# A change to a kernel

A Trainium2 kernel in raw Bass. Each change is traced through the code before it is run; then its result is given, and at the end why.

## The kernel

This version passes the check below. Parts that the changes do not touch are left out, as marked.

~~~python
from contextlib import ExitStack
import numpy as np
import concourse.bass as bass
from concourse import mybir
F32 = mybir.dt.float32
F32R = mybir.dt.float32r
U32 = mybir.dt.uint32
BF16 = mybir.dt.bfloat16
I32 = mybir.dt.int32
ALU = mybir.AluOpType
ACT = mybir.ActivationFunctionType
AX = mybir.AxisListType
B, T, D = 32, 56, 128
S = 1500
NH, HD = 16, 8
NKV = 4
N = B * T
TP = 2 * T
NT = N // TP
# ... lines 20 to 23 left out
HQ = NH * T
NP = B // 2
HALF = HQ // 2
GH = 4
NG = NH // GH
# ... lines 29 to 31 left out
E, F, TOPK = 8, 512, 2
CAP = max(1, int(1.25 * N / E))
SLOTS = E * CAP
NQ = SLOTS // TP
# ... lines 36 to 41 stand in the diff
VW = HD + 1
VROW = NH * VW + 14
NGRP = 4
BARRED = 1024
# ... lines 46 to 52 left out
W_COLS = [("qk", D + NKV * HD), ("v", NKV * HD), ("proj", D), ("xq", D), ("xqp", D), ("xk", D),
          ("xv", D), ("out", D), ("gate", D), ("gamma", 1), ("beta", 1), ("b_out", D), ("b_gate", D),
          ("router", E), ("b_router", E)]
C_COLS = [("ident", 128), ("causal", T), ("mask8", NH // 2), ("mask16", NH), ("mask4", GH), ("cosq", T), ("sinq", T),
          ("cosa", HD), ("sina", HD), ("before", TP), ("ones", TP), ("iota", E), ("slot", E),
          ("edge", NQ + 1), ("within", TP), ("high", TOPK * NT), ("low", TOPK * NT)]
def columns(cols):
    at, out = 0, {}
# ... lines 61 to 65 left out
C_AT, C_N = columns(C_COLS)
def strided(ap, dims, off=0):
    return bass.AP(ap.tensor, ap.offset + off, [list(ap.ap[0])] + [list(d) for d in dims])
# ... lines 69 to 71 left out
class Own:
    def __init__(self, eng, sem):
        self.eng, self.sem, self.n = eng, sem, 0
    def mark(self, ins):
        ins.then_inc(self.sem, 1)
        self.n += 1
    def settle(self):
        self.eng.wait_ge(self.sem, self.n)
    def link(self, ins):
        self.mark(ins)
        self.settle()
# ... lines 83 to 85 left out
    def sb(self, name, shape, dt=F32):
        return self.ctx.enter_context(self.nc.sbuf_tensor(name, shape, dt))
    def sem(self, name):
        return self.ctx.enter_context(self.nc.semaphore(name))
def layernorm_dve(own, rows, src, dst, stats, mv, rstd, std_wanted, std_done, signal=None):
    for t in range(NT):
        own.mark(own.eng.bn_stats(stats[0:rows, t, :], src[0:rows, t, :]))
    own.settle()
    for t in range(NT):
        own.mark(own.eng.bn_aggr(mv[0:rows, t, :], stats[0:rows, t, :]))
    own.settle()
    own.eng.tensor_scalar(rstd[0:rows, 0, :], mv[0:rows, :, 1], EPS_LN, None, ALU.add).then_inc(std_wanted, 1)
    own.eng.wait_ge(std_done[0], std_done[1])
    own.link(own.eng.reciprocal(rstd[0:rows, 1, :], rstd[0:rows, 0, :]))
    for t in range(NT):
        ins = own.eng.tensor_scalar(dst[0:rows, t, :], src[0:rows, t, :], mv[0:rows, t, 0:1],
                                    rstd[0:rows, 1, t:t + 1], ALU.subtract, ALU.mult)
        if signal is None:
            own.mark(ins)
        else:
            ins.then_inc(signal, 1)
    if signal is None:
        own.settle()
# ... lines 109 to 112 left out
def variance(dve, at, n):
# ... lines 114 to 116 left out
    dve.tensor_tensor(d, stats[:, :, 1], stats[:, :, 4], ALU.subtract).then_inc(at["var_made"], 1)
    positive(dve, at["rstd_made"], RSTD_STEPS * n)
    dve.tensor_tensor(v, stats[:, :, 2], stats[:, :, 5], ALU.add).then_inc(at["var_made"], 1)
    dve.wait_ge(at["var_made"], done + 2)
    dve.scalar_tensor_tensor(out=d, in0=d, scalar=float(D // 4), in1=d, op0=ALU.mult, op1=ALU.mult)\
       .then_inc(at["var_made"], 1)
    dve.wait_ge(at["var_made"], done + 3)
    dve.scalar_tensor_tensor(out=v, in0=v, scalar=float(D * EPS_LN), in1=d, op0=ALU.add, op1=ALU.add)\
       .then_inc(at["var_made"], 1)
def inverse_deviation(pool, at, n):
    scaled, v, mean, rstd, shift = (at[m][:] for m in ("scaled", "square", "mean", "rstd", "shift"))
    share, minus_half = (at["whole"][:, m, :] for m in range(2))
    pool.wait_ge(at["var_made"], VAR_STEPS * (n + 1))
    steps = ((scaled, v, share, ALU.mult), (rstd, scaled, minus_half, ALU.pow),
             (mean, at["stats"][:, :, 1], at["stats"][:, :, 4], ALU.add),
             (mean, mean, minus_half, ALU.mult), (shift, mean, rstd, ALU.mult))
    for step, (out, in0, in1, op) in enumerate(steps):
# ... lines 134 to 144 left out
def self_attention(nc, psum, wt, ct, x1, xq_split, start, tables, ins):
# ... lines 146 to 148 left out
    C = lambda n: ct[:, C_AT[n][0]:C_AT[n][1]]
    ident = C("ident")
    NQK = D + NKV * HD
    NHK = NH + NKV
# ... lines 153 to 155 left out
    with ExitStack() as ctx:
        k = Core(nc, ctx)
        xT = k.sb("a_xT", [128, N])
        xr = k.sb("a_xr", [TP, NT, D])
# ... lines 160 to 167 left out
        qbd = k.sb("a_qbd", [128, 2, 2, NH // 2, T])
# ... lines 169 to 171 left out
        rden = k.sb("a_rden", [TP, 2, 2 * GH * NKV])
        y = k.sb("a_y", [TP, 2, GT, D])
        yT = k.sb("a_yT", [128, GN])
        res = k.sb("a_res", [TP, GT, D])
        xn = k.sb("a_xn", [TP, GT, D])
# ... lines 177 to 202 left out
        turned, y_made, yT_made, yT_out, pr_made = (k.sem("a_turned"), k.sem("a_y_made"), k.sem("a_yT_made"),
# ... lines 204 to 215 left out
        heads = lambda a, g: flat(a, g).rearrange("p (h d) -> p h d", d=HD)
        group = lambda g: slice(g * GN, (g + 1) * GN)
# ... lines 218 to 246 left out
        def _(pe):
# ... lines 248 to 309 left out
            def turn_out(g):
                pe.wait_ge(o_out, GT * (g + 1))
                pick = strided(ident, [[32, NKV], [1, VW]])
                for i in range(GT):
                    for l in range(GH):
                        at = (GH * (i % 2) + l) * LANE
                        mm = pe.matmul(psum[0:TP, 6 + i // 2, at:at + LANE], oAll[:, g % 2, l, i * TP:(i + 1) * TP],
                                       pick, start=True, stop=True)
                    if i % 2:
                        mm.then_inc(turned, 1)
# ... lines 320 to 393 left out
        def _(act):
# ... lines 395 to 413 left out
            def exponential(n):
# ... lines 415 to 417 left out
                act.activation(prob[:, n % 3, :].rearrange("p (a c) -> p a c", a=2),
                               psum[:, 2 * (n % 2):2 * (n % 2) + 2, 0:HALF], ACT.Exp,
                               scale=HD ** -0.5).then_inc(e_made, 1)
            def attended(m):
                act.wait_ge(o_made, m + 1)
                g, i = divmod(m, GT)
                if g >= 2 and i == 0:
                    act.wait_ge(turned, 2 * (g - 1))
# ... lines 426 to 457 left out
            act.copy(cr[:], ct[:, C_AT["ident"][0]:C_AT["causal"][1]]).then_inc(rounded, 1)
# ... lines 459 to 462 left out
            for n in range(25):
# ... lines 464 to 473 left out
                if n == 7:
                    act.copy(noder[:].rearrange("p (c h t) -> p c h t", c=BQ, h=NH),
                             strided(node32[:], [[T, BQ], [0, NH], [1, T]])).then_inc(table_made, 1)
# ... lines 477 to 489 left out
        def _(dve):
            own = Own(dve, own_v)
            own.link(dve.memset(vx[:], 0.0))
            dve.memset(vx[:, :, :, HD:HD + 1], 1.0).then_inc(vx_ready, 1)
# ... lines 494 to 501 left out
            def squares(g):
                dve.wait_ge(sq_out, g + 1)
                dve.tensor_reduce(nrm[:, 0, g, :], heads(sq, g), AX.X, ALU.add).then_inc(nrm_in, 1)
# ... lines 505 to 513 left out
            def unit(g):
                own.settle()
                dve.tensor_tensor(heads(t1, g % 2), heads(t1, g % 2), strided(nrm[:, 0, g, :], [[1, GT * NHK], [0, HD]]),
                                  ALU.mult).then_inc(qn_made, 1)
# ... lines 518 to 522 left out
            def normalise(g):
                for a in range(2):
                    dve.wait_ge(turned, 2 * g + a + 1)
# ... lines 526 to 534 left out
            def first_norm(g):
# ... lines 536 to 539 left out
                dve.tensor_tensor(res[:], psum[0:TP, 6, 0:GT * D].rearrange("p (t d) -> p t d", t=GT), xr[:, tiles, :],
                                  ALU.add).then_inc(res_made, 1)
# ... lines 542 to 551 left out
                for i in range(GT):
                    dve.tensor_scalar(x1[:, GT * g + i, :], res[:, i, :], mv[:, i, 0:1], dev[:, g % 2, i:i + 1],
                                      ALU.subtract, ALU.mult).then_inc(x1_made, 1)
            def rotate_queries(g):
                for m, (tab, bank) in enumerate((("cosq", 7), ("sinq", 6))):
# ... lines 557 to 559 left out
                    dve.tensor_tensor(q_ab[:, m, :].rearrange("p (b q) -> p b q", q=T),
                                      psum[:, bank, 0:GN].rearrange("p (b q) -> p b q", q=T),
                                      strided(C(tab), [[0, 2 * GT], [1, T]]), ALU.mult).then_inc(q_rot, 1)
# ... lines 563 to 565 left out
                dve.tensor_tensor(q_sum[:, g % 2, :], q_ab[:, 0, :], q_ab[:, 1, :], ALU.add).then_inc(q_summed, 1)
# ... lines 567 to 615 left out
        def _(pool):
            pool.memset(start["vx"][:], 1.0)
            for m, value in enumerate((1.0 / D, -0.5)):
                pool.memset(start["whole"][:, m, :], value).then_inc(whole_made, 1)
# ... lines 620 to 647 left out
            for n in range(NP):
# ... lines 649 to 654 left out
                pool.tensor_tensor(qbd[:, n % 2, :, :, :],
                                   strided(qT[:, g % 2, at:at + TP], [[T, 2], [0, NH // 2], [1, T]]),
                                   strided(C("mask8"), [[0, 2], [1, NH // 2], [0, T]]), ALU.mult).then_inc(spread, 1)
# ... lines 658 to 669 left out
def cross_attention(nc, psum, wt, ct, xq_split, tables, o_dram, start, ctx_in):
    hat_dram, node_dram = tables
    C = lambda n: ct[:, C_AT[n][0]:C_AT[n][1]]
    ident = C("ident")
    NVG = NH // VH
    OC = VH * T
    with ExitStack() as ctx:
# ... lines 677 to 736 left out
        def _(sp):
# ... lines 738 to 758 left out
            def stack_keys(i, n, g):
# ... lines 760 to 762 left out
                for row, part in ((0, khi), (1, khi), (2, klo)):
                    sp.dma_start(stack[32 * row:32 * row + 32, n % 2, g, :].bitcast(F32),
                                 part[32 * g:32 * g + 32, n % 2, :].bitcast(F32)).then_inc(stack_got[n % 2], 16)
# ... lines 766 to 794 left out
        def _(pe):
# ... lines 796 to 843 left out
            def vals(i, n, r):
                if r == 2:
                    pe.wait_ge(m_made, seq(i, n) + 1)
                elif not isinstance(i, int) or n + 1 < B:
                    pe.wait_ge(k_crossed, NB * (seq(i, n) + 1) + r + 1)
                elif r == 1:
                    pe.wait_ge(v_out, NB * seq(i, n) + 1)
                for c in range(PIECE):
                    at = (PIECE * r + c) * CH
                    mm = pe.matmul(psum[0:CH, BX, c * D:(c + 1) * D], xT[:, n % 2, at:at + CH], W("xv"),
# ... lines 854 to 865 left out
            def period(i, p):
                for c in range(NC):
# ... lines 868 to 879 left out
                    if c == 6 and live(i, p + 1):
                        pe.wait_ge(g_max, seq(i, p + 1) + 1)
                        pe.wait_ge(v_out, NB * seq(i, p + 1) + 2)
                        pe.transpose(psum[0:NMX, BX, 0:128], mx1[:], ident).then_inc(gT_made, 1)
# ... lines 884 to 892 left out
        def _(act):
# ... lines 894 to 906 left out
            def period(i, p):
                for c in range(NC):
# ... lines 909 to 915 left out
                    if c in VALUES_AT and live(i, p + 1):
# ... lines 917 to 920 left out
                        act.copy(vx[:, n % 2, PIECE * r:PIECE * (r + 1), 0:NH * VW]
                                 .rearrange("p c (h d) -> p c h d", h=NH)[:, :, :, 0:HD],
                                 psum[0:CH, BX, 0:512].rearrange("p (c h d) -> p c h d", c=PIECE, h=NH))\
# ... lines 924 to 940 left out
        def _(dve):
            partner = [f // HD * HD + (f % HD + HD // 2) % HD for f in range(32)]
            def reduce(i, n, j):
# ... lines 944 to 947 left out
                dve.tensor_reduce(mx[:, m, r:r + 1], psum[:, BK + (seq(0, n) * NU + j) % 2, 0:KB], AX.X, ALU.max)\
                   .then_inc(g_red, 1)
            def rotate(i, n, r):
# ... lines 951 to 953 left out
                dve.tensor_tensor(t[:, 0, :], psum[:, BX, 0:KB], rope[:, 0, :], ALU.mult).then_inc(k_rot, 1)
# ... lines 955 to 961 left out
            def negate(i, n):
                dve.wait_ge(gT_made, seq(i, n) + 1)
                positive(dve, m_got[(n - 1) % 2], 16 * QC * (pair(i, n - 1) + 1))
                dve.tensor_scalar(mneg[:], psum[0:NMX, BX, 0:128], -1.0, None, ALU.mult)\
                   .then_inc(m_made, 1)
            STATS_AT = (5, 6, 7, 9, 10, 11)
            def period(i, p):
                for c in range(NC):
# ... lines 970 to 975 left out
                    if c == 4 and live(i, p + 1):
                        dve.wait_ge(g_red, NU * (seq(i, p + 1) + 1))
                        dve.tensor_reduce(mx1[:], mx[:], AX.X, ALU.max).then_inc(g_max, 1)
# ... lines 979 to 987 left out
        def _(pool):
            mask4 = C("mask4")
            def spread_max(i, n):
                positive(pool, g_made, NU * (seq(i, n) - 1))
                at = seq(i, n) * T
                pool.tensor_tensor(qmax[:, n % 2, :, :], strided(qh[:, bass.ds(at, T)].bitcast(F32), [[0, NH], [1, T]]),
                                   strided(C("mask16"), [[1, NH], [0, T]]), ALU.mult).then_inc(qm_made, 1)
            def spread(i, n, j):
# ... lines 996 to 998 left out
                pool.tensor_tensor(qstack[0:96, n % 2, j, :, :].rearrange("p g (h q) -> p g h q", h=GH),
                                   strided(qs[:, n % 2, :, :], [[T, NG], [0, GH], [1, T]]),
                                   strided(mask4[0:96], [[0, NG], [1, GH], [0, T]]), ALU.mult).then_inc(qk_made, 1)
            def add_turned(i, n, r):
                t = kt[:, r, :, :]
                pool.wait_ge(k_crossed, NB * seq(i, n) + r + 1)
                pool.tensor_tensor(t[:, 1, :], t[:, 1, :], tab[:, 1, r * KB:(r + 1) * KB], ALU.mult)\
                    .then_inc(k_turned, 1)
                pool.wait_ge(k_turned, NB * seq(i, n) + r + 1)
                pool.tensor_tensor(t[:, 0, :], t[:, 0, :], t[:, 1, :], ALU.add).then_inc(k_sum, 1)
            def low_keys(i, n, r):
                cols = slice(r * KB, (r + 1) * KB)
                pool.wait_ge(k_hi, NB * seq(i, n) + r + 1)
                pool.tensor_tensor(klo[:, n % 2, cols], kt[:, r, 0, :], khi[:, n % 2, cols].bitcast(F32),
                                   ALU.subtract).then_inc(k_split, 1)
# ... lines 1014 to 1029 left out
                    add_turned(i, p + 2, 2)
                    low_keys(i, p + 2, 1)
                if live(i, p + 3):
                    spread_max(i, p + 3)
# ... lines 1034 to 1040 stand in the diff
    ident = C("ident")
    OC = VH * T
    SEG = N // 4
    with ExitStack() as ctx:
        k = Core(nc, ctx)
        o = k.sb("c_o", [128, NT, 2 * VH, TP])
        att = k.sb("c_att", [TP, NT, D])
        gated = k.sb("c_gated", [TP, NT, D])
# ... lines 1049 to 1055 stand in the diff
        rt = k.sb("c_rt", [TP, 8, NT, E])
        col = k.sb("c_col", [TP, 2, NT])
        top = k.sb("c_top", [TP, NT, 8])
        topi = k.sb("c_topi", [TP, NT, 8], U32)
        topf = k.sb("c_topf", [TP, NT, 8])
        rowf = k.sb("c_rowf", [TP, TOPK, NT])
        block_of = k.sb("c_block_of", [TP, TOPK * NT])
        within = k.sb("c_within", [TP, TOPK * NT])
        parts = k.sb("c_parts", [TP, TOPK * NT, 2 * NQ], BF16)
# ... lines 1065 to 1071 stand in the diff
        b1s = k.sb("c_b1", [128, E, FT])
        b2s = k.sb("c_b2", [128, E])
        hid = k.sb("c_hid", [128, 2, FT, CAP])
        xb = k.sb("c_xb", [TP, NQ, D])
        xbT = k.sb("c_xbT", [128, SLOTS])
        obT = k.sb("c_obT", [128, SLOTS])
        picked = o[0:TP].rearrange("p b c t -> p (b c t)")[:, 0:TOPK * NT * D]\
                        .rearrange("p (n t d) -> p n t d", n=TOPK, t=NT)
        y = att
        rest = TOPK * NT * D
# ... lines 1082 to 1087 stand in the diff
        own_v = k.sem("c_own_v")
        oT_made, att_out, aT_made, aT_out, w_made, a_out, cT_made, cT_out, g_made, g_out, sig_out = (
            k.sem("c_oT_made"), k.sem("c_att_out"), k.sem("c_aT_made"), k.sem("c_aT_out"), k.sem("c_w_made"),
            k.sem("c_a_out"), k.sem("c_cT_made"), k.sem("c_cT_out"), k.sem("c_g_made"), k.sem("c_g_out"),
# ... lines 1092 to 1095 left out
        e_in, e_out, sel_made, p_made, hot_made = (
            k.sem("c_e_in"), k.sem("c_e_out"), k.sem("c_sel"), k.sem("c_p_made"), k.sem("c_hot"))
        cleared, zeroed, kept = k.sem("c_cleared"), k.sem("c_zeroed"), k.sem("c_kept")
        queued = [k.sem(f"c_queued_{n}") for n in range(NQ // 4)]
        bT_made, bT_out, h_made, h_out, z_made, z_out = (k.sem("c_bT_made"), k.sem("c_bT_out"), k.sem("c_h_made"),
                                                         k.sem("c_h_out"), k.sem("c_z_made"), k.sem("c_z_out"))
        zT_made, zT_out = k.sem("c_zT_made"), k.sem("c_zT_out")
        less_made = k.sem("c_less_made")
        placed, found_made, index_made, shifted = (k.sem("c_placed"), k.sem("c_found_made"), k.sem("c_index_made"),
# ... lines 1105 to 1107 left out
        weights_made, second_weighted = k.sem("c_weights_made"), k.sem("c_second_weighted")
        block = ctx.enter_context(nc.Block())
        @block.sync
        def _(sp):
# ... lines 1112 to 1115 left out
            for n in range(TOPK):
                sp.dma_start(made_rows[:, n], xb[:, 0:NT, :]).then_inc(zeroed, 16)
            sp.dma_start(w1s[:], w1).then_inc(got_f, 16)
            sp.dma_start(w2s[:], w2).then_inc(got_f, 16)
            sp.dma_start(b1s[:], b1).then_inc(got_f, 16)
# ... lines 1121 to 1127 stand in the diff
                    sp.dma_start(picked[:, c, 4 * n:4 * n + 4, :], made_rows[:, c, 4 * n:4 * n + 4, :])\
                      .then_inc(got[n], 16)
            out_rows = out.rearrange("(t p) d -> p t d", p=TP)
            for n in range(4):
                sp.wait_ge(fin, 4 * n + 4)
                sp.dma_start(out_rows[:, 4 * n:4 * n + 4, :], gated[:, 4 * n:4 * n + 4, :]).then_inc(stored, 16)
            sp.wait_ge(zeroed, 16 * TOPK)
            sp.wait_ge(stored, 64)
        @block.gpsimd
# ... lines 1137 to 1149 stand in the diff
                for j in range(2 * n, 2 * n + 2):
                    pool.indirect_dma_start(
# ... lines 1152 to 1157 stand in the diff
                pe.wait_ge(waited, t + 1)
                mm = pe.transpose(psum[:, bank + t // 4, (t % 4) * TP:(t % 4 + 1) * TP], src[:, t, :],
                                  ident[0:rows, 0:rows])
                if t % 4 == 3:
                    mm.then_inc(made, 1)
        def product(pe, made, ready, src, weights, bank):
            for t in range(NT):
                if t % 4 == 0:
                    pe.wait_ge(ready, t // 4 + 1)
                mm = pe.matmul(psum[0:TP, bank + t // 4, (t % 4) * D:(t % 4 + 1) * D], src[:, t * TP:(t + 1) * TP],
                               weights, start=True, stop=True)
                if t % 4 == 3:
                    mm.then_inc(made, 1)
        @block.tensor
        def _(pe):
# ... lines 1173 to 1184 stand in the diff
            product(pe, g_made, cT_out, cT, W("gate"), 0)
            pe.wait_ge(g_out, 4)
            for n in range(5):
                for t in range(4 * n, min(4 * n + 4, NT)):
                    pe.wait_ge(x2_made, t + 1)
                    mm = pe.transpose(psum[:, 4 + n, (t % 4) * TP:(t % 4 + 1) * TP], x2[:, t, :], ident[0:TP, 0:TP])
                    if t % 4 == 3:
                        mm.then_inc(x2T_made, 1)
                if n >= 1:
                    pe.wait_ge(x2T_out, n)
                    for t in range(4 * n - 4, 4 * n):
                        mm = pe.matmul(psum[0:TP, 0, t * E:(t + 1) * E], x2T[:, t * TP:(t + 1) * TP], W("router"),
                                       start=True, stop=True)
            mm.then_inc(l_made, 1)
            pe.wait_ge(sel_made, 1)
            pe.matmul(psum[0:TP, 1, 0:NT * E], C("before")[0:TP], rt[:, 2, :, :], start=True, stop=True)
# ... lines 1201 to 1208 stand in the diff
            pe.wait_ge(got_f, 64)
            def turn_in(n):
                pe.wait_ge(queued[n], 64)
                positive(pe, bT_out, n)
                for i in range(4):
                    mm = pe.transpose(psum[:, 5, i * TP:(i + 1) * TP], xb[:, 4 * n + i, :], ident[0:TP, 0:TP])
                mm.then_inc(bT_made, 1)
            def hidden(e):
# ... lines 1217 to 1223 stand in the diff
                              start=True, stop=True).then_inc(h_made, 1)
            def outcome(e):
                positive(pe, z_out, e)
                for f in range(FT):
                    pe.wait_ge(h_out, FT * e + f + 1)
                    mm = pe.matmul(psum[:, 4, 0:CAP], w2s[:, e, f, :], hid[:, e % 2, f, :],
                                   start=(f == 0), stop=(f == FT - 1))
                mm.then_inc(z_made, 1)
            turned, brought = 0, 0
            for e in range(E + 1):
                if e < E:
                    while brought < GROUPS[e]:
                        turn_in(brought)
                        brought += 1
                    hidden(e)
# ... lines 1239 to 1260 stand in the diff
                for n in range(4):
                    act.wait_ge(made, n + 1)
                    act.copy(dst[:, n * SEG:(n + 1) * SEG], psum[:, 4 + n, 0:SEG]).then_inc(out_sem, 1)
            evacuate(aT_made, aT_out, cT)
# ... lines 1265 to 1267 left out
            act.activation(x2[:], x2[:], ACT.Sigmoid).then_inc(sig_out, 1)
# ... lines 1269 to 1272 left out
            act.activation(rt[:, 1, :, :], rt[:, 0, :, :], ACT.Exp).then_inc(e_out, 1)
            act.wait_ge(got_f, 64)
            brought = 0
            for e in range(E):
                while brought < GROUPS[e]:
# ... lines 1278 to 1280 left out
                for f in range(FT):
# ... lines 1282 to 1284 left out
                    act.activation(hid[:, e % 2, f, :], psum[:, f, 0:CAP], ACT.Gelu, bias=b1s[:, e, f:f + 1])\
                       .then_inc(h_out, 1)
            def finish(n):
                act.wait_ge(shifted, n + 1)
                for t in range(4 * n, 4 * n + 4):
                    act.activation(gated[:, t, :], y[:, t, :], ACT.Identity, bias=col[:, 0, t:t + 1],
                                   scale=rstd[:, 1, t:t + 1]).then_inc(fin, 1)
            def weighted(n):
                act.wait_ge(got[n], 16 * TOPK)
                for t in range(4 * n, 4 * n + 4):
                    act.activation(picked[:, 1, t, :], picked[:, 1, t, :], ACT.Copy, scale=wk[:, 1, t:t + 1])\
                       .then_inc(second_weighted, 1)
# ... lines 1297 to 1304 left out
                    finish(n - 1)
            finish(3)
        @block.vector
# ... lines 1308 to 1322 stand in the diff
            for n in range(4):
                dve.wait_ge(w_made, n + 1)
                dve.tensor_tensor(four(gated, n), bank4(n), strided(W("b_out")[0:TP], [[0, 4], [1, D]]),
                                  ALU.add).then_inc(a_out, 4)
            for n in range(4):
                dve.wait_ge(g_made, n + 1)
# ... lines 1329 to 1338 stand in the diff
            own.link(dve.tensor_reduce(col[:, 0, :], rt[:, 3, :, :], AX.X, ALU.max))
            spread = lambda n: strided(col[:, n, :], [[1, NT], [0, E]])
            dve.tensor_tensor(rt[:, 0, :, :], rt[:, 3, :, :], spread(0), ALU.subtract).then_inc(e_in, 1)
            dve.wait_ge(e_out, 1)
            own.link(dve.tensor_reduce(col[:, 0, :], rt[:, 1, :, :], AX.X, ALU.add))
            own.link(dve.reciprocal(col[:, 1, :], col[:, 0, :]))
            own.link(dve.tensor_tensor(rt[:, 1, :, :], rt[:, 1, :, :], spread(1), ALU.mult))
            for t in range(NT):
                own.mark(dve.max(top[:, t, :], rt[:, 1, t, :]))
            own.settle()
            for t in range(NT):
                own.mark(dve.max_index(topi[:, t, :], top[:, t, :], rt[:, 1, t, :]))
            own.settle()
            own.link(dve.tensor_copy(topf[:], topi[:]))
            iota = strided(C("iota")[0:TP], [[0, NT], [1, E]])
            for n in range(TOPK):
                own.mark(dve.tensor_tensor(rt[:, 6 + n, :, :], iota, strided(topf[:, :, n:n + 1], [[8, NT], [0, E]]),
                                           ALU.is_equal))
# ... lines 1357 to 1368 stand in the diff
                                       ALU.add))
            for n in range(TOPK):
                own.mark(dve.tensor_tensor(rt[:, 2 + n, :, :], rt[:, 0, :, :], rt[:, 6 + n, :, :], ALU.mult))
            own.settle()
# ... lines 1373 to 1402 stand in the diff
                own.mark(dve.tensor_tensor(rt[:, 2 + n, :, :], rt[:, 4, :, :], rt[:, 6 + n, :, :], ALU.mult))
            own.settle()
            own.link(dve.tensor_reduce(wk[:], rt[:, 2:4, :, :], AX.X, ALU.add))
            own.link(dve.tensor_tensor(col[:, 0, :], wk[:, 0, :], wk[:, 1, :], ALU.add))
            own.link(dve.tensor_scalar(col[:, 1, :], col[:, 0, :], 1e-6, None, ALU.max))
            own.link(dve.reciprocal(col[:, 0, :], col[:, 1, :]))
            dve.tensor_tensor(wk[:], wk[:], strided(col[:, 0, :], [[0, TOPK], [1, NT]]), ALU.mult)\
               .then_inc(weights_made, 1)
            dve.wait_ge(weights_made, 1)
            def expert_out(e):
                dve.wait_ge(z_made, e + 1)
                dve.tensor_scalar(obT[:, e * CAP:(e + 1) * CAP], psum[:, 4, 0:CAP], b2s[:, e:e + 1], None,
                                  ALU.add).then_inc(z_out, 1)
            def rows_out(n):
                dve.wait_ge(zT_made, n + 1)
                dve.wait_ge(bT_made, (2 * n + 1) // 4 + 1)
                dve.tensor_copy(xb[:, 2 * n:2 * n + 2, :],
# ... lines 1420 to 1429 stand in the diff
                q = slice(4 * n, 4 * n + 4)
                dve.wait_ge(std_out, 2 + n)
                own.link(dve.reciprocal(rstd[:, 1, q], rstd[:, 0, q]))
                dve.scalar_tensor_tensor(out=col[:, 0, q], in0=mv[:, q, 0], scalar=-1.0, in1=rstd[:, 1, q],
                                         op0=ALU.mult, op1=ALU.mult).then_inc(shifted, 1)
# ... lines 1435 to 1446 stand in the diff
                for t in tiles:
                    own.mark(dve.bn_aggr(mv[:, t, :], stats[:, t, :]))
                own.settle()
                dve.tensor_scalar(rstd[:, 0, 4 * n:4 * n + 4], mv[:, 4 * n:4 * n + 4, 1], EPS_LN, None, ALU.add)\
                   .then_inc(std_in, 1)
                if n >= 1:
                    finish(n - 1)
            finish(3)
def decoder_layer(nc, x_rows, x_cols, ctx_in, wpack, cpack, rope, hats, nodes, w1, b1, w2, b2, out):
# ... lines 1456 to 1462 stand in the diff
        psum = ctx.enter_context(nc.psum_tensor("psum", [128, 8, 512], F32))
        wt = k.sb("wt", [128, W_N])
        ct = k.sb("ct", [128, C_N])
        x1 = k.sb("x1", [TP, NT, D])
        start = {"xin": k.sb("xin", [128, 2, NC, D]), "tab": k.sb("tab", [128, 2, S]),
                 "vx": k.sb("cross_vx", [CH, 2, NC, VROW]), "whole": k.sb("whole", [CH, 2, NC]),
                 "qh": k.sb("q_high", [128, N], F32R),
# ... lines 1470 to 1474 left out
        hat_dram = nc.dram_tensor("bias_hats", [1 + 2 * HAT, S], F32, kind="Internal").ap()
        self_attention(nc, psum, wt, ct, x1, xq_split, start, (hat_dram, node_dram),
                       (x_rows, x_cols, wpack, cpack, ctx_in, rope, hats, nodes))
        cross_attention(nc, psum, wt, ct, xq_split, (hat_dram, node_dram), o_dram, start, ctx_in)
        mix_and_experts(nc, psum, wt, ct, x1, o_dram, tokens, made, (w1, b1, w2, b2), out)
def resize_weights(n_in, n_out):
    step = n_in / n_out
    at = (np.arange(n_out) + 0.5) * step - 0.5
    w = np.maximum(0.0, 1.0 - np.abs(at[None, :] - np.arange(n_in)[:, None]) / max(step, 1.0))
    return w / w.sum(0, keepdims=True)
def rotary(positions, width):
    half = width // 2
    inv = (np.float32(1.0) / np.float32(10000.0) ** (np.arange(0, width, 2, dtype=np.float32) / np.float32(width)))
    ang = (np.arange(positions, dtype=np.float32)[:, None] * inv[None, :].astype(np.float32)).astype(np.float32)
# ... lines 1489 to 1495 left out
def constants():
# ... lines 1497 to 1500 left out
    p = np.arange(128)
    put("ident", np.eye(128))
    put("mask16", (p[:, None] // HD == np.arange(NH)[None, :]) * 1.0)
    put("mask8", (p[:, None] % 64 // HD == np.arange(NH // 2)[None, :]) * 1.0)
    put("mask4", ((p[:, None] % 32) // HD == np.arange(GH)[None, :]) * 1.0)
    cq, sq, _ = rotary(T, HD)
    put("cosq", cq[:, p % HD].T * HD ** -0.5)
    put("sinq", sq[:, p % HD].T * HD ** -0.5)
    t = np.arange(T)
# ... lines 1510 to 1512 left out
    put("cosa", cq[np.arange(TP) % T])
    put("sina", sq[np.arange(TP) % T])
    put("before", (np.arange(TP)[:, None] < np.arange(TP)[None, :]) * 1.0)
# ... lines 1516 to 1522 stand in the diff
    put("within", np.tile(np.arange(TP), (128, 1)))
    ck, sk, _ = rotary(S, HD)
    rope = np.stack([ck[:, p % HD].T, sk[:, p % HD].T], 1).astype(np.float32)
    pos = np.arange(BIAS_LEN, dtype=np.float32)
    dist = np.abs(pos[None, :] - pos[:, None])
    bias = np.exp(-dist * np.float32(0.1)) - dist * np.float32(0.05)
    whole = 2 * S // 4
    hat = np.rint(resize_weights(BIAS_LEN, S) * whole)
    base = (bias.astype(np.float64) @ resize_weights(BIAS_LEN, T)) / whole
# ... lines 1532 to 1535 left out
    for n in range(NC):
        cols = slice(n * CH, (n + 1) * CH)
        touched = np.nonzero(hat[:, cols].sum(1))[0]
        assert len(touched) <= HAT
        for r, j in enumerate(touched):
            for off, part in ((0, hi), (HAT, lo)):
                hats[1 + off + r, cols] = hat[j, cols]
                nodes[n // BQ, off + r, n % BQ, :] = part[j]
    return c, rope, hats, nodes.reshape(128, BQ * T)
def kernel(x, ctx_1024, L0_attn_Wq, L0_attn_Wkv, L0_attn_Wproj, L0_xattn_Wqkv, L0_xattn_Wout, L0_xattn_b_out,
           L0_xattn_Wgate, L0_xattn_b_gate, L0_xattn_gamma, L0_xattn_beta, L0_ffn_w_router, L0_ffn_b_router,
           L0_ffn_w1, L0_ffn_b1, L0_ffn_w2, L0_ffn_b2):
    import concourse.bacc as bacc
    from concourse.bass_utils import run_bass_kernel_spmd
    a = {n: np.asarray(v) for n, v in locals().items() if n[0] in "xcL" and not n.startswith("concourse")}
    x = a["x"].reshape(N, D)
    wqkv = a["L0_xattn_Wqkv"]
# ... lines 1553 to 1562 stand in the diff
    arrays = {
        "x_rows": x, "x_cols": x.T, "ctx_in": np.pad(a["ctx_1024"].reshape(B, NC, CH, D).transpose(0, 2, 1, 3), ((0, 0), (0, 128 - CH), (0, 0), (0, 0))), "wpack": wpack, "cpack": cpack, "rope": rope,
        "hats": hats, "nodes": nodes,
        "w1": a["L0_ffn_w1"].transpose(1, 0, 2),
        "b1": a["L0_ffn_b1"].reshape(E, FT, 128).transpose(2, 0, 1),
        "w2": a["L0_ffn_w2"].reshape(E, FT, 128, D).transpose(2, 0, 1, 3),
# ... lines 1569 to 1572 left out
    args = [nc.dram_tensor(n, v.shape, F32, kind="ExternalInput").ap() for n, v in arrays.items()]
    out = nc.dram_tensor("out", (N, D), F32, kind="ExternalOutput").ap()
    decoder_layer(nc, *args, out)
    r = run_bass_kernel_spmd(nc, [arrays], core_ids=[0])
    return r.results[0]["out"].reshape(B, T, D)
~~~

## The check

Each version is built for the chip and then run in the instruction-level simulator with its race detector on. The run must end, and the outputs must be finite and agree with the reference within bounds. A version can fail by a data race, a semaphore race, a deadlock, NaN or inf, wrong values, a read of memory that it has not written, or a refusal by the build. The simulator fills memory that was never written with NaN and refuses most reads of bytes that still belong to an earlier tile.

## Change 1, to the kernel above

~~~diff
--- before.py
+++ after.py
@@ -36,6 +36,7 @@
 FAR = 2 * SLOTS
 PART = 64
 NOWHERE = 4 * N
+WHOLE = 2.0 ** 23
 FT = F // 128
 EPS_LN = 1e-5
 EPS_NORM = 1e-6
@@ -1034,7 +1035,7 @@
             periods(pool, period)
 def mix_and_experts(nc, psum, wt, ct, x1, o_dram, tokens, made, ins, out):
     w1, b1, w2, b2 = ins
-    token_rows = tokens.rearrange("(t p) d -> p t d", p=TP)
+    token_rows = tokens.rearrange("(n t p) d -> p n t d", n=TOPK, p=TP)
     made_rows = made.rearrange("(n t p) d -> p n t d", n=TOPK, p=TP)
     W = lambda n: wt[:, W_AT[n][0]:W_AT[n][1]]
     C = lambda n: ct[:, C_AT[n][0]:C_AT[n][1]]
@@ -1049,7 +1050,7 @@
         x2 = k.sb("c_x2", [TP, NT, D])
         cT = k.sb("c_cT", [128, N])
         x2T = cT
-        rden = k.sb("c_rden", [TP, 2, NH])
+        rden = k.sb("c_rden", [TP, 2, 2 * NH])
         mv = k.sb("c_mv", [TP, NT, 2])
         stats = k.sb("c_stats", [TP, NT, 6])
         rstd = k.sb("c_rstd", [TP, 2, NT])
@@ -1065,7 +1066,6 @@
         hot = k.sb("c_hot", [TP, TOPK * NT, TP], BF16)
         found = k.sb("c_found", [TP, 6, NQ])
         back = k.sb("c_back", [TP, NQ], U32)
-        pick = k.sb("c_pick", [TP, NQ], U32)
         wk = k.sb("c_wk", [TP, TOPK, NT])
         w1s = k.sb("c_w1", [128, E, F])
         w2s = k.sb("c_w2", [128, E, FT, D])
@@ -1082,6 +1082,8 @@
         reached = o[0:TP].rearrange("p b c t -> p (b c t)")[:, rest:rest + TOPK * NT * (NQ + 1)]\
                          .rearrange("p (q j) -> p q j", j=NQ + 1)
         rest += TOPK * NT * (NQ + 1)
+        run = o[0:TP].rearrange("p b c t -> p (b c t)")[:, rest + TOPK * NT * NQ:rest + TOPK * NT * NQ + 2 * (8 + NT) * E]\
+                     .rearrange("p (n t e) -> p n t e", n=2, e=E)
         inside = o[0:TP].rearrange("p b c t -> p (b c t)")[:, rest:rest + TOPK * NT * NQ]\
                         .rearrange("p (q j) -> p q j", j=NQ)
         got_o, got_f = [k.sem(f"c_got_o_{n}") for n in range(4)], k.sem("c_got_f")
@@ -1121,7 +1123,8 @@
             sp.dma_start(b2s[:], b2).then_inc(got_f, 16)
             sp.wait_ge(x2_made, NT)
             for n in range(4):
-                sp.dma_start(token_rows[:, 4 * n:4 * n + 4, :], x2[:, 4 * n:4 * n + 4, :]).then_inc(kept, 16)
+                for c in range(TOPK):
+                    sp.dma_start(token_rows[:, c, 4 * n:4 * n + 4, :], x2[:, 4 * n:4 * n + 4, :]).then_inc(kept, 16)
             sp.wait_ge(placed, 16 * NQ)
             for n in range(4):
                 for c in range(TOPK):
@@ -1137,13 +1140,24 @@
         def _(pool):
             pool.wait_ge(cT_made, 4)
             pool.tensor_tensor(gated[:], gated[:], x1[:], ALU.subtract).then_inc(less_made, 1)
+            last = slice(NT - 4, NT)
+            pool.tensor_tensor(x1[:, last, :], x1[:, last, :], x1[:, last, :], ALU.add).then_inc(less_made, 1)
+            pool.wait_ge(less_made, 2)
+            pool.wait_ge(sig_out, 1)
+            pool.tensor_tensor(gated[:, last, :], gated[:, last, :], x2[:, last, :], ALU.mult).then_inc(less_made, 1)
+            pool.wait_ge(less_made, 3)
+            pool.tensor_tensor(gated[:, last, :], gated[:, last, :], x1[:, last, :], ALU.add).then_inc(less_made, 1)
             pool.wait_ge(index_made, 1)
-            pool.wait_ge(kept, 64)
+            for q in (8, 24):
+                pool.tensor_tensor(hot[:, q:q + 8, :], strided(C("within")[0:TP], [[0, 8], [1, TP]]),
+                                   strided(within[:, q:q + 8], [[1, 8], [0, TP]]), ALU.is_equal).then_inc(less_made, 1)
+            pool.wait_ge(index_made, 2)
+            pool.wait_ge(kept, 16 * 4 * TOPK)
             pool.wait_ge(zeroed, 16 * TOPK)
             for j in range(NQ):
                 pool.indirect_dma_start(
                     out=xb[:, j, :], out_offset=None, in_=tokens,
-                    in_offset=bass.IndirectOffsetOnAxis(ap=pick[:, j:j + 1], axis=0), bounds_check=N - 1,
+                    in_offset=bass.IndirectOffsetOnAxis(ap=back[:, j:j + 1], axis=0), bounds_check=TOPK * N - 1,
                     oob_is_err=False).then_inc(queued[j // 4], 16)
             for n in range(NQ // 2):
                 pool.wait_ge(zT_out, n + 1)
@@ -1152,6 +1166,10 @@
                         out=made, out_offset=bass.IndirectOffsetOnAxis(ap=back[:, j:j + 1], axis=0),
                         in_=xb[:, j, :], in_offset=None, bounds_check=TOPK * N - 1, oob_is_err=False)\
                         .then_inc(placed, 16)
+            for n in range(1, 4):
+                part = picked[:, 1, 4 * n:4 * n + 4, :]
+                pool.wait_ge(second_weighted, 4 * (n + 1))
+                pool.tensor_tensor(part, part, x2[:, 4 * n:4 * n + 4, :], ALU.add).then_inc(less_made, 1)
         GROUPS = [-(-(e + 1) * CAP // (4 * TP)) for e in range(E)]
         def turn(pe, made, waited, src, rows, bank):
             for t in range(NT):
@@ -1173,12 +1191,14 @@
             for t in range(NT):
                 if t % 4 == 0:
                     pe.wait_ge(got_o[t // 4], 16)
-                if t >= 2:
-                    pe.wait_ge(att_out, t - 1)
+                if t >= 8 and t % 2 == 0:
+                    pe.wait_ge(att_out, t - 6)
                 for l in range(2 * VH):
                     at = 128 * l - VW * (l % 2)
-                    mm = pe.transpose(psum[0:TP, t % 2, at:at + 128], o[:, t, l, :], ident)
-                mm.then_inc(oT_made, 1)
+                    mm = pe.transpose(psum[0:TP, t % 8, at:at + 128], o[:, t, l, :], ident)
+                if t % 2:
+                    mm.then_inc(oT_made, 1)
+            pe.wait_ge(att_out, NT)
             turn(pe, aT_made, att_out, att, TP, 4)
             product(pe, w_made, aT_out, cT, W("out"), 0)
             turn(pe, cT_made, a_out, gated, TP, 4)
@@ -1201,8 +1221,10 @@
             pe.matmul(psum[0:TP, 2, 0:NT * E], C("ones")[0:TP], rt[:, 2, :, :], start=True, stop=True)\
               .then_inc(p_made, 1)
             for q in range(TOPK * NT):
-                if q % 8 == 0:
-                    pe.wait_ge(hot_made, q // 8 + 1)
+                if q % 16 == 0:
+                    pe.wait_ge(hot_made, q // 16 + 1)
+                elif q % 8 == 0:
+                    pe.wait_ge(less_made, 5 + q // 16)
                 mm = pe.matmul(psum[0:TP, 3, 0:2 * NQ], hot[:, q, :], parts[:, q, :], start=(q == 0),
                                stop=(q == TOPK * NT - 1))
             mm.then_inc(found_made, 1)
@@ -1217,7 +1239,7 @@
                 pe.wait_ge(bT_out, GROUPS[e])
                 for f in range(FT):
                     if e == 0 and f == 3:
-                        pe.wait_ge(index_made, 1)
+                        pe.wait_ge(index_made, 2)
                     if e >= 1:
                         pe.wait_ge(h_out, FT * (e - 1) + f + 1)
                     pe.matmul(psum[:, f, 0:CAP], w1s[:, e, f * 128:(f + 1) * 128], xbT[:, e * CAP:(e + 1) * CAP],
@@ -1239,22 +1261,22 @@
                     if e + 1 < E and brought < GROUPS[e + 1]:
                         turn_in(brought)
                         brought += 1
-                if e >= 1:
+                if e >= 1 and e < E:
                     outcome(e - 1)
-                whole = e - 1 if e < E else E
-                if e == E:
-                    pe.wait_ge(z_out, E)
-                elif whole > 0:
-                    pe.wait_ge(z_out, whole)
-                while whole > 0 and turned < NQ and (turned + 2) * TP <= whole * CAP:
-                    n = turned // 2
-                    if n >= 2:
-                        pe.wait_ge(zT_out, n - 1)
-                    for j in range(2):
-                        mm = pe.transpose(psum[0:TP, 6 + n % 2, j * D:(j + 1) * D],
-                                          obT[:, (turned + j) * TP:(turned + j + 1) * TP], ident)
-                    mm.then_inc(zT_made, 1)
-                    turned += 2
+                for whole in ((e - 1,) if e < E else (E - 1, E)):
+                    if whole == E:
+                        outcome(E - 1)
+                    if whole > 0:
+                        pe.wait_ge(z_out, whole)
+                    while whole > 0 and turned < NQ and (turned + 2) * TP <= whole * CAP:
+                        n = turned // 2
+                        if n >= 2:
+                            pe.wait_ge(zT_out, n - 1)
+                        for j in range(2):
+                            mm = pe.transpose(psum[0:TP, 6 + n % 2, j * D:(j + 1) * D],
+                                              obT[:, (turned + j) * TP:(turned + j + 1) * TP], ident)
+                        mm.then_inc(zT_made, 1)
+                        turned += 2
         @block.scalar
         def _(act):
             def evacuate(made, out_sem, dst):
@@ -1308,15 +1330,13 @@
         def _(dve):
             own = Own(dve, own_v)
             dve.memset(xb[:], 0.0).then_inc(cleared, 1)
-            for t in range(NT):
-                dve.wait_ge(oT_made, t + 1)
-                p = psum[0:TP, t % 2, :]
-                own.link(dve.reciprocal(strided(rden[:, t % 2, :], [[4, 4], [1, 4]]),
-                                        strided(p, [[32, 4], [128, 4]], HD)))
-                dve.tensor_tensor(strided(att[:, t, :], [[4 * HD, 4], [HD, 4], [1, HD]]),
-                                  strided(p, [[32, 4], [128, 4], [1, HD]]),
-                                  strided(rden[:, t % 2, :], [[4, 4], [1, 4], [0, HD]]), ALU.mult)\
-                   .then_inc(att_out, 1)
+            for g in range(NT // 2):
+                dve.wait_ge(oT_made, g + 1)
+                p, over = psum[0:TP, 2 * (g % 4), :], rden[:, g % 2, :]
+                own.link(dve.reciprocal(strided(over, [[8, 4], [1, 8]]), strided(p, [[32, 4], [128, 8]], HD)))
+                dve.tensor_tensor(strided(att[:, 2 * g, :], [[HD, 4], [4 * HD, 8], [1, HD]]),
+                                  strided(p, [[32, 4], [128, 8], [1, HD]]),
+                                  strided(over, [[8, 4], [1, 8], [0, HD]]), ALU.mult).then_inc(att_out, 2)
             four = lambda a, n: a[:, 4 * n:4 * n + 4, :]
             rows = lambda name: strided(W(name)[0:TP], [[0, 4], [1, D]])
             bank4 = lambda n: psum[0:TP, n, 0:512].rearrange("p (t d) -> p t d", t=4)
@@ -1329,10 +1349,13 @@
                 dve.tensor_tensor(four(x2, n), bank4(n), rows("b_gate"), ALU.add).then_inc(g_out, 1)
             dve.wait_ge(sig_out, 1)
             dve.wait_ge(less_made, 1)
-            own.link(dve.tensor_tensor(gated[:], gated[:], x2[:], ALU.mult))
-            own.link(dve.scalar_tensor_tensor(out=gated[:], in0=x1[:], scalar=2.0, in1=gated[:],
-                                              op0=ALU.mult, op1=ALU.add))
+            most = slice(0, NT - 4)
+            own.link(dve.tensor_tensor(gated[:, most, :], gated[:, most, :], x2[:, most, :], ALU.mult))
+            own.link(dve.scalar_tensor_tensor(out=gated[:, most, :], in0=x1[:, most, :], scalar=2.0,
+                                              in1=gated[:, most, :], op0=ALU.mult, op1=ALU.add))
+            dve.wait_ge(less_made, 4)
             layernorm_dve(own, TP, gated, x2, stats, mv, rstd, std_in, (std_out, 1), x2_made)
+            own.mark(dve.memset(run, 0.0))
             dve.wait_ge(l_made, 1)
             own.link(dve.tensor_tensor(rt[:, 3, :, :], psum[0:TP, 0, 0:NT * E].rearrange("p (t e) -> p t e", e=E),
                                        strided(W("b_router")[0:TP], [[0, NT], [1, E]]), ALU.add))
@@ -1357,12 +1380,14 @@
             own.settle()
             dve.tensor_tensor(rt[:, 2, :, :], rt[:, 6, :, :], rt[:, 7, :, :], ALU.add).then_inc(sel_made, 1)
             dve.wait_ge(p_made, 1)
-            own.link(dve.memset(rt[:, 3, 0, :], 0.0))
-            own.link(dve.tensor_copy(rt[:, 4, :, :], psum[0:TP, 2, 0:NT * E].rearrange("p (t e) -> p t e", e=E)))
-            for t in range(1, NT):
-                own.link(dve.tensor_tensor(rt[:, 3, t, :], rt[:, 3, t - 1, :], rt[:, 4, t - 1, :], ALU.add))
+            own.link(dve.tensor_copy(run[:, 0, 9:8 + NT, :],
+                                     psum[0:TP, 2, 0:(NT - 1) * E].rearrange("p (t e) -> p t e", e=E)))
+            for n in range(4):
+                of = run[:, n % 2]
+                own.link(dve.tensor_tensor(run[:, 1 - n % 2, 8:, :], of[:, 8:, :], of[:, 8 - 2 ** n:8 + NT - 2 ** n, :],
+                                           ALU.add))
             own.link(dve.tensor_tensor(rt[:, 4, :, :], psum[0:TP, 1, 0:NT * E].rearrange("p (t e) -> p t e", e=E),
-                                       rt[:, 3, :, :], ALU.add))
+                                       run[:, 0, 8:, :], ALU.add))
             own.link(dve.tensor_scalar(rt[:, 0, :, :], rt[:, 4, :, :], float(CAP), float(FAR), ALU.is_ge, ALU.mult))
             own.link(dve.tensor_tensor(rt[:, 0, :, :], rt[:, 0, :, :], rt[:, 4, :, :], ALU.add))
             own.link(dve.tensor_tensor(rt[:, 0, :, :], rt[:, 0, :, :], strided(C("slot")[0:TP], [[0, NT], [1, E]]),
@@ -1373,30 +1398,27 @@
             own.link(dve.tensor_reduce(rowf[:], rt[:, 2:4, :, :], AX.X, ALU.add))
             Q = TOPK * NT
             slot = rowf[:].rearrange("p n t -> p (n t)")
+            own.link(dve.tensor_scalar(block_of[:], slot, 1.0 / TP, 0.5 - 0.5 / TP, ALU.mult, ALU.subtract))
+            own.link(dve.tensor_scalar(block_of[:], block_of[:], WHOLE, None, ALU.add))
+            own.link(dve.tensor_scalar(block_of[:], block_of[:], WHOLE, None, ALU.subtract))
+            dve.scalar_tensor_tensor(out=within[:], in0=block_of[:], scalar=-float(TP), in1=slot,
+                                     op0=ALU.mult, op1=ALU.add).then_inc(index_made, 1)
             own.link(dve.tensor_tensor(reached, strided(slot, [[1, Q], [0, NQ + 1]]),
                                        strided(C("edge")[0:TP], [[0, Q], [1, NQ + 1]]), ALU.is_ge))
-            own.mark(dve.tensor_reduce(block_of[:], reached[:, :, 1:NQ], AX.X, ALU.add))
             own.link(dve.tensor_tensor(inside, reached[:, :, 0:NQ], reached[:, :, 1:NQ + 1], ALU.subtract))
-            own.mark(dve.scalar_tensor_tensor(out=within[:], in0=block_of[:], scalar=-float(TP), in1=slot,
-                                              op0=ALU.mult, op1=ALU.add))
             for m, name in enumerate(("high", "low")):
                 own.mark(dve.tensor_tensor(parts[:, :, m * NQ:(m + 1) * NQ], inside,
                                            strided(C(name)[0:TP], [[1, Q], [0, NQ]]), ALU.mult))
             own.settle()
-            for q in range(0, Q, 8):
+            for q in (0, 16):
                 dve.tensor_tensor(hot[:, q:q + 8, :], strided(C("within")[0:TP], [[0, 8], [1, TP]]),
                                   strided(within[:, q:q + 8], [[1, 8], [0, TP]]), ALU.is_equal).then_inc(hot_made, 1)
             dve.wait_ge(found_made, 1)
             own.link(dve.tensor_copy(found[:, 0:2, :], psum[0:TP, 3, 0:2 * NQ].rearrange("p (m j) -> p m j", m=2)))
             own.link(dve.scalar_tensor_tensor(out=found[:, 2, :], in0=found[:, 0, :], scalar=float(PART),
                                               in1=found[:, 1, :], op0=ALU.mult, op1=ALU.add))
-            own.link(dve.tensor_scalar(found[:, 3, :], found[:, 2, :], 0.0, float(NOWHERE), ALU.is_equal, ALU.mult))
-            own.link(dve.scalar_tensor_tensor(out=found[:, 4, :], in0=found[:, 2, :], scalar=-1.0, in1=found[:, 3, :],
-                                              op0=ALU.add, op1=ALU.add))
-            own.link(dve.tensor_scalar(found[:, 5, :], found[:, 4, :], float(N), -float(N), ALU.is_ge, ALU.mult))
-            own.link(dve.tensor_tensor(found[:, 5, :], found[:, 5, :], found[:, 4, :], ALU.add))
-            own.link(dve.tensor_copy(back[:], found[:, 4, :]))
-            dve.tensor_copy(pick[:], found[:, 5, :]).then_inc(index_made, 1)
+            own.link(dve.tensor_scalar(found[:, 3, :], found[:, 2, :], -1.0, float(NOWHERE), ALU.mult, ALU.add))
+            dve.tensor_copy(back[:], found[:, 3, :]).then_inc(index_made, 1)
             own.link(dve.scalar_tensor_tensor(out=rt[:, 4, :, :], in0=rt[:, 4, :, :], scalar=float(CAP),
                                               in1=rt[:, 1, :, :], op0=ALU.is_lt, op1=ALU.mult))
             for n in range(TOPK):
@@ -1420,10 +1442,12 @@
                                 psum[0:TP, 6 + n % 2, 0:2 * D].rearrange("p (t d) -> p t d", t=2)).then_inc(zT_out, 1)
             done = 0
             for e in range(E):
-                expert_out(e)
+                if e < E - 1:
+                    expert_out(e)
                 while done < NQ // 2 and (done + 1) * 2 * TP <= e * CAP:
                     rows_out(done)
                     done += 1
+            expert_out(E - 1)
             for n in range(done, NQ // 2):
                 rows_out(n)
             def finish(n):
@@ -1435,12 +1459,16 @@
             for n in range(4):
                 tiles = range(4 * n, 4 * n + 4)
                 dve.wait_ge(got[n], 16 * TOPK)
+                if n >= 1:
+                    dve.wait_ge(less_made, 6 + n)
                 for t in tiles:
                     own.mark(dve.scalar_tensor_tensor(out=y[:, t, :], in0=picked[:, 0, t, :], scalar=wk[:, 0, t:t + 1],
-                                                      in1=x2[:, t, :], op0=ALU.mult, op1=ALU.add))
+                                                      in1=x2[:, t, :] if n == 0 else picked[:, 1, t, :],
+                                                      op0=ALU.mult, op1=ALU.add))
                 own.settle()
-                dve.wait_ge(second_weighted, 4 * (n + 1))
-                own.link(dve.tensor_tensor(four(y, n), four(y, n), picked[:, 1, 4 * n:4 * n + 4, :], ALU.add))
+                if n == 0:
+                    dve.wait_ge(second_weighted, 4)
+                    own.link(dve.tensor_tensor(four(y, 0), four(y, 0), picked[:, 1, 0:4, :], ALU.add))
                 for t in tiles:
                     own.mark(dve.bn_stats(stats[:, t, :], y[:, t, :]))
                 own.settle()
@@ -1456,7 +1484,7 @@
     xq_split = nc.dram_tensor("xq_split", [2, B, 32, NG, T], F32, kind="Internal").ap()
     node_dram = nc.dram_tensor("bias_nodes", [128, BQ * HQ], F32, kind="Internal").ap()
     o_dram = nc.dram_tensor("o_sums", [NT, 128, 2 * VH, 2, T], F32, kind="Internal").ap()
-    tokens = nc.dram_tensor("tokens", [N, D], F32, kind="Internal").ap()
+    tokens = nc.dram_tensor("tokens", [TOPK * N, D], F32, kind="Internal").ap()
     made = nc.dram_tensor("made", [TOPK * N, D], F32, kind="Internal").ap()
     with ExitStack() as ctx:
         k = Core(nc, ctx)
@@ -1516,7 +1544,7 @@
     put("ones", np.ones((TP, TP)))
     put("iota", np.tile(np.arange(E), (128, 1)))
     put("slot", np.tile(np.arange(E) * CAP, (128, 1)))
-    dest = 1 + np.arange(TP)[:, None] + TP * np.arange(TOPK * NT)[None, :]
+    dest = NOWHERE - (np.arange(TP)[:, None] + TP * np.arange(TOPK * NT)[None, :])
     put("high", dest // PART)
     put("low", dest % PART)
     put("edge", np.tile(TP * np.arange(NQ + 1), (128, 1)))
@@ -1553,10 +1581,11 @@
     partner = np.arange(D) // HD * HD + (np.arange(D) % HD + HD // 2) % HD
     wq, wk, wv = wqkv[:D], wqkv[D:2 * D], wqkv[2 * D:]
     lanes = np.arange(D).reshape(NKV, GH, HD).transpose(1, 0, 2).reshape(-1)
+    turned = np.arange(D).reshape(4, 4, HD).transpose(1, 0, 2).reshape(-1)
     rows = lambda v: np.broadcast_to(v[None, :], (128, v.shape[0]))
     wpack = np.concatenate(
         [a["L0_attn_Wq"].T[:, lanes], a["L0_attn_Wkv"].T, a["L0_attn_Wproj"].T[lanes], wq.T, wq[partner].T, wk.T,
-         wv.T, a["L0_xattn_Wout"].T, a["L0_xattn_Wgate"].T, a["L0_xattn_gamma"][:, None],
+         wv.T, a["L0_xattn_Wout"].T[turned], a["L0_xattn_Wgate"].T, a["L0_xattn_gamma"][:, None],
          a["L0_xattn_beta"][:, None], rows(a["L0_xattn_b_out"]), rows(a["L0_xattn_b_gate"]),
          a["L0_ffn_w_router"], rows(a["L0_ffn_b_router"])], axis=1)
     cpack, rope, hats, nodes = constants()
~~~

### Trace

1. Hunks in order.
- `WHOLE = 2.0 ** 23` is added.
- `token_rows` gains a copy axis n, and `tokens` grows to TOPK*N rows.
- `rden` widens to 2*NH, and `pick` goes.
- `run` is a new alias in `o`.
- sp stores `x2` twice per group into `token_rows`, counted on `kept`.
- Pool takes the last four tiles of the gate mix, half of `hot`, and adds of `x2` into `picked[:, 1]`, all counted on `less_made`. Gather now indexes by `back`.
- PE o-transposes use banks 0 to 7. `hot` waits, the `index_made` target and the tail of the expert loop change.
- DVE processes tile pairs, forms the prefix sum in `run`, gets `block_of` by rounding, builds `back` in one step, and moves the last `expert_out`.
- `dest` is inverted, and the rows of W("out") are permuted.

2. Sizes: N=1792, TP=112, NT=16, CAP=280, SLOTS=2240, NQ=20, FAR=4480, NOWHERE=7168. VH is not printed, but the four l places of 128 columns fit one bank, so 2*VH=4.

3. Bank reuse. Tile t writes bank t%8, and `pe.wait_ge(att_out, t - 6)` applies at even t>=8. t=8 needs 2, which is pair g=0 (banks 0 and 1); t=14 needs 8, which is g=3 (banks 6 and 7). DVE waits `oT_made` g+1, raised at odd t, and adds 2 per pair, ending at 16. `pe.wait_ge(att_out, NT)` then protects banks 4 to 7 before `turn`. Matmuls complete in program order, so the odd tile's signal covers the even tile.

4. Pair addressing. `[[32, 4], [128, 8]]` from bank 2*(g%4): l=4 lands at column 512, the next bank's start. The greatest offset from bank 6 is 96+896+8=1000, below 1024. `att` gets b*8+l*32+d, and l=4 steps 128 into tile 2g+1. The old feature was b*32+l*8+d. `turned` sends new (l, b, d) to old (b, l, d), so `Wout.T[turned]` matches. `rden` uses 8b+l<32.

5. Does `run` collide? `o` has 16*4*112=7168 floats. `picked` ends at 4096, `reached` at 4768, `inside` at 5408 and `run` at 5792. The o-transposes are finished by `oT_made` 8, which DVE has waited for. The memset is marked and the next link settles it.

6. Prefix by hand. Counts of tiles 0..14 go to places 9..23 of half 0, and place 8 is zero. The shifts are 1, 2, 4, 8; n=3 reads `of[:, 0:16]` in half 1 and writes half 0. Places 0..7 of both halves keep the memset. The result is the exclusive sum in `run[:, 0, 8:]`, as read.

7. Pool gate mix. `less_made` counts 1 (subtract), 2 (x1 doubled), 3 (times sigmoid, after `sig_out`), 4 (sum). DVE touches only tiles 0..11 until `dve.wait_ge(less_made, 4)`, and only then overwrites `x2`. All operands are SBUF, so the Pool ban on PSUM is respected.

8. `hot` halves. Pool writes q=8..15 (`less_made` 5) and 24..31 (6); DVE writes 0..7 and 16..23 (`hot_made` 1, 2). PE waits `hot_made` 1, `less_made` 5, `hot_made` 2, `less_made` 6 at q=0, 8, 16, 24. Pool's wait for `within` is `index_made` 1, and its wait for `back` is 2. The counts agree.

9. What does the rounding give for `block_of`? The lines are `tensor_scalar(block_of[:], slot, 1.0 / TP, 0.5 - 0.5 / TP, ALU.mult, ALU.subtract)`, then plus `WHOLE`, then minus `WHOLE`, each stored in an F32 tile.
- Slot 2239: 19.9911-0.4955=19.4955. Above 2^23 the fp32 spacing is 1, so 19 results, correct.
- Slot 112: 1-0.4955=0.5045. Adding 2^23 gives 8388609, and the block is 1, correct.
- Slot 56: 0.5-0.4955=0.0045 gives 0, correct.
- Slot 0: 0-0.4955=-0.4955. The sum 8388607.5045 lies below 2^23, where fp32 spacing is 0.5. The nearest value is 8388607.5, so subtraction leaves -0.5.
- Slot 27: 0.2411-0.4955=-0.2545, nearer -0.5 than 0, so -0.5.
- Slot 28: -0.2455 gives 0.
Slots 0..27 therefore get block -0.5. The Trainium skill's VectorE page gives fp32 compute, and the stored tile is fp32 in any case, so no wider value survives between instructions.

10. Is that absorbed later? `within` = -112*block_of + slot gives 56..83 for slots 0..27. `hot` compares with 0..111, so these tokens mark rows 56..83, shared with the true slots 56..83. `inside` comes from `reached` and still places them in block 0. The matmul thus adds two `dest` values in each of rows 56..83 of column 0 where both slots are occupied, and leaves rows 0..27 at zero.
The index is -found+7168. Rows 0..27 get 7168, beyond `bounds_check=TOPK * N - 1` = 3583, and are skipped. Rows 56..83 get i+j-7168, negative for any i, j<=3583 (at most -2). The printed code does not fix how a negative float becomes U32: either huge and skipped, or clamped to a wrong row. Neither yields the right token. `xb` was cleared and `made` zeroed, so the skipped case is finite and lacks expert results.

11. Are slots 0..27 in use? They are expert 0's first 28 assignments among 3584 over eight experts. Position 0 exists as soon as expert 0 is chosen once, and about 448 choices are expected. Those tokens keep nonzero `wk`, since that mask tests only position < CAP, so y lacks a weighted expert term for up to 56 token copies. The final normalisation keeps the discrepancy visible.

12. `dest` encoding otherwise. 7168-index lies in 3585..7168; high is at most 112 and low at most 63, exact in BF16. Duplicate token rows make `back` valid for gather, and `kept` 16*4*2=128 matches eight stores.

13. Expert tail. At e=8, PE turns pair 7 after `z_out` 7 ((14+2)*112=1792<=1960), then runs `outcome(7)`. DVE raises `z_out` 7 at e=6 and takes pair 7 at e=7, then `expert_out(7)`. No cycle appears. Pool's final adds reach `less_made` 7, 8, 9 and DVE waits 6+n for n=1..3, after `second_weighted` 4(n+1).

14. Weighing. Synchronisation, space and aliasing close. The rounding constant 2^23 fails for the negative inputs of slots 0..27, on every schedule, whenever expert 0 has more than 56 tokens. An index conversion that stops the simulator is a lesser possibility. The forecast is finite but wrong output rows for expert 0's earliest tokens.

Verdict before the run: it gives wrong values (chance of passing: 5 in 100).

### Result

The version was refused by the build.

~~~text
AssertionError: tensor_tensor on nc.gpsimd: is_equal with in0 dt.float32, in1 dt.float32 and out dt.bfloat16 has no Pool-engine datapath: with a floating-point out the Pool engine runs only pow, or add, subtract and mult on floating-point inputs (neuron-cc: NCC_IBIR766 "the Pool engine only supports pow/add/subtract/mult for float TensorTensor", or NCC_IXCG966 / NCC_IXCG083 when in0 is a 32- or 64-bit integer); use nc.vector.tensor_tensor
  line 1604, in kernel: decoder_layer(nc, *args, out)
  line 1507, in decoder_layer: mix_and_experts(nc, psum, wt, ct, x1, o_dram, tokens, made, (w1, b1, w2, b2), out)
  line 1139, in mix_and_experts: @block.gpsimd
  line 1152, in _: pool.tensor_tensor(hot[:, q:q + 8, :], strided(C("within")[0:TP], [[0, 8], [1, TP]]),
~~~

## Trying a fix

The message refuses is_equal on nc.gpsimd with two float32 inputs and a bfloat16 output: with a floating-point output the Pool engine runs only pow, or add, subtract and mult. The change gave Pool `hot` for q=8 and q=24, and `hot` is BF16. Tracing counts in step 8 could not show this. The comparison has to run on VectorE, as the message advises. All four blocks of eight then raise `hot_made` 1 to 4; Pool loses two increments of `less_made`, so its last adds give 5, 6 and 7. VectorE also has to wait for its own write of `within`. No other printed Pool line compares. Step 9 separately found rounding that leaves -0.5 for slots 0 to 27; 1.5*2^23 keeps those sums where the spacing is 1.

~~~diff
--- before.py
+++ after.py
@@ -37,5 +37,5 @@
 PART = 64
 NOWHERE = 4 * N
-WHOLE = 2.0 ** 23
+WHOLE = 1.5 * 2.0 ** 23
 FT = F // 128
 EPS_LN = 1e-5
@@ -1148,8 +1148,4 @@
             pool.wait_ge(less_made, 3)
             pool.tensor_tensor(gated[:, last, :], gated[:, last, :], x1[:, last, :], ALU.add).then_inc(less_made, 1)
-            pool.wait_ge(index_made, 1)
-            for q in (8, 24):
-                pool.tensor_tensor(hot[:, q:q + 8, :], strided(C("within")[0:TP], [[0, 8], [1, TP]]),
-                                   strided(within[:, q:q + 8], [[1, 8], [0, TP]]), ALU.is_equal).then_inc(less_made, 1)
             pool.wait_ge(index_made, 2)
             pool.wait_ge(kept, 16 * 4 * TOPK)
@@ -1222,8 +1218,6 @@
               .then_inc(p_made, 1)
             for q in range(TOPK * NT):
-                if q % 16 == 0:
-                    pe.wait_ge(hot_made, q // 16 + 1)
-                elif q % 8 == 0:
-                    pe.wait_ge(less_made, 5 + q // 16)
+                if q % 8 == 0:
+                    pe.wait_ge(hot_made, q // 8 + 1)
                 mm = pe.matmul(psum[0:TP, 3, 0:2 * NQ], hot[:, q, :], parts[:, q, :], start=(q == 0),
                                stop=(q == TOPK * NT - 1))
@@ -1411,5 +1405,6 @@
                                            strided(C(name)[0:TP], [[1, Q], [0, NQ]]), ALU.mult))
             own.settle()
-            for q in (0, 16):
+            dve.wait_ge(index_made, 1)
+            for q in range(0, Q, 8):
                 dve.tensor_tensor(hot[:, q:q + 8, :], strided(C("within")[0:TP], [[0, 8], [1, TP]]),
                                   strided(within[:, q:q + 8], [[1, 8], [0, TP]]), ALU.is_equal).then_inc(hot_made, 1)
@@ -1461,5 +1456,5 @@
                 dve.wait_ge(got[n], 16 * TOPK)
                 if n >= 1:
-                    dve.wait_ge(less_made, 6 + n)
+                    dve.wait_ge(less_made, 4 + n)
                 for t in tiles:
                     own.mark(dve.scalar_tensor_tensor(out=y[:, t, :], in0=picked[:, 0, t, :], scalar=wk[:, 0, t:t + 1],
~~~

VectorE made all of `hot` before the change, so the build should accept it. `hot_made` reaches 4, `less_made` ends at 7, and the final waits ask for 5, 6 and 7. With the new constant slot 0 rounds to block 0 and slot 2239 to 19. No space is added. The remaining risk is a race the refused build hid, such as the reuse of `rden[:, g % 2]` two pairs later with only engine order behind it. A pass is likelier than not. Chance of passing: 77 in 100.

The patched version failed with a data race.

~~~text
RaceCondition: Single-core race (core 0)
WRITE(x1) without proper synchronization with prior op READ(x1) which is Pool instruction #635, but this WRITE is only synchronized with Pool instructions through #634.
Prior Instruction I-6204 :  PL TensorTensor wait:S[c_cT_made]>=4 out=[dt.float32@c_gated_set:[[2048, 112], [1, 2048]]] in=[dt.float32@c_gated_set:[[2048, 112], [1, 2048]], dt.float32@x1_set:[[2048, 112], [1, 2048]]] op=AluOpType.subtract  update:S[c_less_made]++1
Current Instruction I-6205 :  PL TensorTensor out=[dt.float32@x1_set+1536:[[2048, 112], [1, 512]]] in=[dt.float32@x1_set+1536:[[2048, 112], [1, 512]], dt.float32@x1_set+1536:[[2048, 112], [1, 512]]] op=AluOpType.add  update:S[c_less_made]++1
~~~

### A second try, on top of the first

The first try's two build-visible and rounding repairs were not contradicted: the build accepted the version, and a race that the refusal had hid now shows. It also lies in the change's own lines. Prior instruction I-6204 is Pool's subtract, which reads all 2048 columns of `x1` and raises `less_made` to 1; it is Pool instruction #635. Current instruction I-6205 doubles `x1[:, last, :]` in place, 512 columns from 1536, yet is synchronised with Pool only through #634. Its write therefore meets a read not known to have ended. The first self-wait, `pool.wait_ge(less_made, 2)`, comes after both. The doubling needs a wait for `less_made` 1 before it. The two later gate steps already wait for 2 and 3, and the final adds touch separate parts, so no other printed Pool write needs one.

~~~diff
--- before.py
+++ after.py
@@ -1142,4 +1142,5 @@
             pool.tensor_tensor(gated[:], gated[:], x1[:], ALU.subtract).then_inc(less_made, 1)
             last = slice(NT - 4, NT)
+            pool.wait_ge(less_made, 1)
             pool.tensor_tensor(x1[:, last, :], x1[:, last, :], x1[:, last, :], ALU.add).then_inc(less_made, 1)
             pool.wait_ge(less_made, 2)
~~~

The subtract itself raises `less_made` to 1, so the wait always ends and orders its read before the write. No count changes: the gate mix still ends at 4 and the last adds at 7. On VectorE the reciprocal of pair g-1, linked before pair g, completes after the multiply of pair g-2, so `rden` is covered by the same kind of count. A further race or a value slip in the parts left out remains possible. Chance of passing: 82 in 100.

The patched version passed the check.

The run confirms that the patch passes the check; the patched version was not run on a chip. It cures the faults, but gives up Pool's share of `hot`. The new constant was not tested alone.

Two statements are false. "VectorE also has to wait for its own write of `within`": two later linked instructions already cover it, so that wait is surplus. "with only engine order behind it": pair g-1's linked reciprocal covers `rden`.

## Why change 1 failed

The rule that decides the refusal comes from the message: what Pool's `tensor_tensor` may compute depends on the ALU operation and the dtypes together. Before the change the comparison into `hot` stood as `dve.tensor_tensor` under `for q in range(0, Q, 8)`, so the engine protected it.

The second fault has another rule, shown by the race report: program order on Pool does not by itself order a write after an earlier Pool read of the same bytes. Before the write, a counted completion of that read, or of something ordered after it, has to be waited for, or an explicit drain has to stand between them. The Trainium skill's GPSIMD page agrees in part: an instruction's completion holds back what waits on its semaphore, and not the next Pool instruction. By the same page a core starts the next instruction once its own share is finished, and here both instructions cover the same partitions. This race is therefore shown by the check's report, and not by any run on a chip.

Before the change the printed lines of `mix_and_experts` only read `x1`. The factor 2 was applied on VectorE by `scalar=2.0`, with the result in `gated`, so no printed line there wrote `x1` after the subtract's read.

On a chip. The build refuses this version, so no program exists and nothing reaches a chip.

The trace in hindsight. Step 8 counted rightly but missed the refusal. It named the Pool writes of `hot`, matched the counts and ended with "The counts agree", without asking whether Pool can run `ALU.is_equal` into BF16. Step 14 then closed synchronisation, space and aliasing and left engine legality out.

The operation and the `BF16` declaration of `hot` are printed. Every Pool `tensor_tensor` printed in full in the kernel before the change uses mult or subtract or add. That was a reason to suspect the new one, though no proof.

Step 7 missed the race. It listed "2 (x1 doubled)" after the subtract, tested the operands for PSUM and the DVE side for order, but did not compare the doubling's write with the subtract's read on Pool itself. So "Synchronisation, space and aliasing close" in step 14 was wrong as well.

The rounding fault of steps 9 and 10 recounts correctly, but no run showed its effect: the build stopped before it, and both tries carried the new constant, with which the spacing is 1 on both sides of the sum and slot 0 gives 0. The predicted wrong values could not have been met before a build refusal.

To carry over. When an elementwise instruction moves from DVE to Pool, check its ALU operation against its input and output dtypes before counting semaphores: by this message, a `tensor_tensor` comparison on F32 inputs with a BF16 output is refused on Pool. Then check each new write against earlier reads of the same bytes on the same engine: it needs a wait or an explicit drain that covers them.
